# Re-spaced setup schedule: interval between the early x blocks and delay between a tile and its evacuation

A Trainium2 kernel in raw Bass, reviewed for correctness before it was run.

## The reference

~~~python
import numpy as np
import jax
import jax.numpy as jnp
def _softmax(x, axis=-1):
    return jax.nn.softmax(x, axis=axis)
def _gelu(x):
    return jax.nn.gelu(x, approximate=True)
def _silu(x):
    return jax.nn.silu(x)
def _sigmoid(x):
    return jax.nn.sigmoid(x)
def _layernorm(x, axis=-1, eps=1e-05):
    m = jnp.mean(x, axis=axis, keepdims=True)
    v = jnp.var(x, axis=axis, keepdims=True)
    return (x - m) / jnp.sqrt(v + eps)
def _scatter_add(tgt, idx, src, axis=0):
    return tgt.at[idx].add(src)
def _segment_sum(src, seg, n):
    return jax.ops.segment_sum(src, seg, n)
kernel_name = 'mk_cond_resid_d2_seqx_r2_108ed7'
def setup_inputs(seed: int=0):
    np.random.seed(seed)
    _w = jnp.asarray
    def _rec_inputs():
        import jax
        import jax.numpy as jnp
        _rk = jax.random.key(seed)
        x = -7.109e-05 + 0.9999 * jax.random.normal(jax.random.fold_in(_rk, 1), (8, 512, 2048), jnp.float32)
        _lenS = 512 - jax.random.randint(jax.random.fold_in(_rk, 7), (8,), 0, max(1, 512 // 4) + 1, jnp.int32)
        _lenS2 = 512 - jax.random.randint(jax.random.fold_in(_rk, 8), (8,), 0, max(1, 512 // 4) + 1, jnp.int32)
        itok_B_4_50 = jax.random.randint(jax.random.fold_in(_rk, 11), (8,), 4, 51, jnp.int32)
        condB_scale = 0.000342416 + 0.0128191 * jax.random.normal(jax.random.fold_in(_rk, 12), (8,), jnp.float32)
        itok_Bx4096x4096_0_255 = jax.random.randint(jax.random.fold_in(_rk, 13), (8, 2048, 2048), 0, 128, jnp.int32)
        condB_wscale = jax.random.uniform(jax.random.fold_in(_rk, 14), (8,), jnp.float32, 0.0, 0.00091742)
        itok_Bx4096_0_255 = jax.random.randint(jax.random.fold_in(_rk, 16), (8, 2048), 0, 128, jnp.int32)
        condB_bscale = jax.random.uniform(jax.random.fold_in(_rk, 17), (8,), jnp.float32, 0.0, 0.000800939)
        return (x, itok_B_4_50, condB_scale, itok_Bx4096x4096_0_255, condB_wscale, itok_Bx4096_0_255, condB_bscale, _lenS)
    x, itok_B_4_50, condB_scale, itok_Bx4096x4096_0_255, condB_wscale, itok_Bx4096_0_255, condB_bscale, _lenS = _rec_inputs()
    def _L0_cond_setup():
        import jax, jax.numpy as jnp
        import numpy as np
        RANK = 16
        ALPHA = 16.0
        SCALING = ALPHA / RANK
        key = jax.random.key(seed)
        k1, k2, k3, k4 = jax.random.split(key, 4)
        batch, n_tok, d_in, d_out, n_adapters, rank = (8, 1024, 2048, 2048, 64, RANK)
        x = jax.random.normal(k1, (batch, n_tok, d_in), dtype=jnp.float32)
        A = jax.random.normal(k2, (n_adapters, d_out, rank), dtype=jnp.float32) * 0.02
        B = jax.random.normal(k3, (n_adapters, rank, d_in), dtype=jnp.float32)
        adapter_ids = jax.random.randint(k4, (batch,), 0, n_adapters, dtype=jnp.int32)
        return {'x': x, 'A': A, 'B': B, 'adapter_ids': adapter_ids}
    _L0_cond_all = _L0_cond_setup()
    _L0_cond_in = {k: v for k, v in _L0_cond_all.items() if k in ('A', 'B')}
    del _L0_cond_all
    def _L1_cond_setup():
        import jax, jax.numpy as jnp
        import numpy as np
        key = jax.random.key(seed)
        ks = jax.random.split(key, 10)
        N, OUT, IN = (8, 2048, 2048)
        B, S = (8, 1024)
        return {'x': jax.random.normal(ks[0], (B, S, IN), dtype=jnp.float32), 'weight': jax.random.normal(ks[1], (OUT, IN), dtype=jnp.float32) * 0.02, 'bias': jax.random.normal(ks[2], (OUT,), dtype=jnp.float32) * 0.02, 'scale': jax.random.normal(ks[3], (N,), dtype=jnp.float32) * 0.01, 'wq': jax.random.randint(ks[4], (N, OUT, IN), 0, 128, dtype=jnp.int32), 'wscale': jax.random.uniform(ks[5], (N,), dtype=jnp.float32) * 0.001, 'wzp': jax.random.randint(ks[6], (N,), 0, 128, dtype=jnp.int32), 'bq': jax.random.randint(ks[7], (N, OUT), 0, 128, dtype=jnp.int32), 'bscale': jax.random.uniform(ks[8], (N,), dtype=jnp.float32) * 0.001, 'bzp': jax.random.randint(ks[9], (N,), 0, 128, dtype=jnp.int32)}
    _L1_cond_all = _L1_cond_setup()
    _L1_cond_in = {k: v for k, v in _L1_cond_all.items() if k in ('weight', 'bias')}
    del _L1_cond_all
    return {'x': x, 'itok_B_4_50': itok_B_4_50, 'condB_scale': condB_scale, 'itok_Bx4096x4096_0_255': itok_Bx4096x4096_0_255, 'condB_wscale': condB_wscale, 'itok_Bx4096_0_255': itok_Bx4096_0_255, 'condB_bscale': condB_bscale, '_lenS': _lenS, 'L0_cond_A': _L0_cond_in['A'], 'L0_cond_B': _L0_cond_in['B'], 'L1_cond_weight': _L1_cond_in['weight'], 'L1_cond_bias': _L1_cond_in['bias']}
def reference(x, itok_B_4_50, condB_scale, itok_Bx4096x4096_0_255, condB_wscale, itok_Bx4096_0_255, condB_bscale, _lenS, L0_cond_A, L0_cond_B, L1_cond_weight, L1_cond_bias):
    import jax
    import jax.numpy as jnp
    def _L0_cond_ref(x, A, B, adapter_ids):
        import jax, jax.numpy as jnp
        import numpy as np
        RANK = 16
        ALPHA = 16.0
        SCALING = ALPHA / RANK
        B_req = B[adapter_ids]
        A_req = A[adapter_ids]
        Bx = jnp.einsum('bni,bri->bnr', x, B_req)
        out = jnp.einsum('bnr,bor->bno', Bx, A_req)
        return out * SCALING
    def _L1_cond_ref(x, weight, bias, scale, wq, wscale, wzp, bq, bscale, bzp):
        import jax, jax.numpy as jnp
        import numpy as np
        f32 = jnp.float32
        dW = jnp.einsum('i,ijk->jk', scale * wscale, wq.astype(f32)) + jnp.dot(scale, wzp.astype(f32))
        W = weight + dW
        db = jnp.einsum('i,ij->j', scale * bscale, bq.astype(f32)) + jnp.dot(scale, bzp.astype(f32))
        b = bias + db
        return jnp.einsum('bsi,oi->bso', x, W) + b
    x = x + _L0_cond_ref(x, L0_cond_A, L0_cond_B, itok_B_4_50)
    x = x + _L1_cond_ref(x, L1_cond_weight, L1_cond_bias, condB_scale, itok_Bx4096x4096_0_255, condB_wscale, _lenS, itok_Bx4096_0_255, condB_bscale, _lenS)
    return x
_drawn_inputs = setup_inputs
def setup_inputs(seed=0):
    import zlib
    import numpy as np
    out = dict(_drawn_inputs(seed))
    spreads = {}
    factors = {'condB_wscale': 64.0, 'condB_bscale': 200.0, 'L1_cond_bias': 200.0}
    for name, (base, spread) in spreads.items():
        noise = np.random.default_rng([zlib.crc32(name.encode()), seed]).standard_normal(out[name].shape)
        drawn = base * np.exp(spread * noise) if base else spread * noise
        out[name] = jnp.asarray(drawn.astype(out[name].dtype))
    for name, factor in factors.items():
        out[name] = (out[name] * factor).astype(out[name].dtype)
    return out
~~~

## The kernel before

This version passed the check below.

Parts that the change does not touch are left out, as marked.

~~~python
def build_program(nc, x, ids, scale, wq, wscale, bq, bscale, zp, lora_a, lora_b, weight, bias, out):
    import concourse.bass as bass
    from concourse import mybir
    from contextlib import ExitStack
    F32, F32R, F16 = mybir.dt.float32, mybir.dt.float32r, mybir.dt.float16
    BF16, I32 = mybir.dt.bfloat16, mybir.dt.int32
    ALU, ACT, AX = mybir.AluOpType, mybir.ActivationFunctionType, mybir.AxisListType
    P = 128
    BATCHES, SEQ, D = x.shape
    OUTS = weight.shape[0]
    ADAPTERS = wq.shape[0]
    RANK = lora_a.shape[2]
    KB = D // P
    BLOCKS = BATCHES * SEQ // P
    PER_BATCH = SEQ // P
    HALF = OUTS // 2
    TILE = 512
    ROWS = HALF // P
    PIECE = 1024
    PIECES = D // PIECE * ADAPTERS
    WQ_SLOTS = 4
    GROUP = 4
    GROUPS = KB // GROUP
    TR_BANKS, ACC_BANKS = 4, 2
    GP = 256
    FIRST = 8
    STEPS = HALF // GP
    STACK = 4 * RANK + 2
    EXP_MASK = 0x7F800000
    SCALE_BITS, INV_BITS = float((2 * 127 + 14) << 23), float((2 * 127) << 23)
    MAX_BITS, MIN_BITS = float(253 << 23), float(1 << 23)
    x_v = x.rearrange("b (t p) i -> (b t) p i", p=P)
    out_v = out.rearrange("b (t p) o -> (b t) p o", p=P)
    w_v = weight.rearrange("(r p) i -> r p i", p=P)
    wq_v = wq.rearrange("a (r p) i -> a r p i", p=P)
    a_v = lora_a.rearrange("n (k p) r -> n p k r", p=P)
    g_dram = nc.dram_tensor("g_stack", (BATCHES, 4 * RANK, OUTS), F32).ap()
    gb_dram = nc.dram_tensor("bias_stack", (2, OUTS), F32).ap()
    KEPT = 3 * BLOCKS // 4
    xt_dram = nc.dram_tensor("xt_parts", (KEPT, P, 2 * KB * P), F16).ap()
    tt_dram = nc.dram_tensor("t_stack", (KEPT, STACK, P), F32).ap()
    bt_dram = nc.dram_tensor("b_parts", (BATCHES, P, KB * 2 * RANK), F16).ap()
    a_dram = nc.dram_tensor("a_parts", (P, 2 * KB * P), F16).ap()
    ctx = ExitStack()
    with ctx:
        def sb(name, shape, dt):
            return ctx.enter_context(nc.sbuf_tensor(name, shape, dt))
        def sem(name):
            return ctx.enter_context(nc.semaphore(name))
        vt0 = sb("vt0", [P, 2, KB, HALF], F16)
        half1 = sb("half1", [P, 2 * KB * HALF], F16)
        vt1 = half1[:].rearrange("p (s k o) -> p s k o", s=2, k=KB)
        vt = [vt0, vt1]
        space = half1[:].bitcast(F32)
        a_nat = space[:, 0:D].rearrange("p (k c) -> p k c", k=KB)
        a_abs = space[:, D:2 * D].rearrange("p (k c) -> p k c", k=KB)
        b_nat = space[:, 2 * D:3 * D]
        bt_all = half1[:, 6 * D:8 * D].rearrange("p (b k c) -> p b k c", b=BATCHES, k=KB)
        x_nat = sb("x_nat", [P, D], F32)
        xt = sb("xt", [P, 2, 2, KB, P], F16)
        xt_more = half1[:, 0:12 * D].rearrange("p (b s k c) -> p b s k c", b=6, s=2, k=KB)
        xt_first = [xt[:, 0], xt[:, 1]] + [xt_more[:, i] for i in (4, 5, 3, 2, 1, 0)]
        x_places = [x_nat[:], space[:, 5 * D:6 * D], x_nat[:], space[:, 0:D]]
        x_places += [x_nat[:], space[:, 0:D], x_nat[:], x_nat[:], x_nat[:]]
        X_OTHER = (1, 3, 5)
        v_other = space[:, 6 * D:7 * D]
        a_first = half1[:, 14 * D:16 * D].rearrange("p (s k c) -> p s k c", s=2, k=KB)
        wq_sb = sb("wq_sb", [P, WQ_SLOTS, PIECE], I32)
        a_again = wq_sb[:].rearrange("p s c -> p (s c)").bitcast(F16)[:, 0:2 * D].rearrange(
            "p (s k c) -> p s k c", s=2, k=KB)
        v_nat = sb("v_nat", [P, D], F32)
        junk = sb("junk", [P, PIECE], BF16)
        g_f = sb("g_f", [P, GP], F32)
        g_hi = sb("g_hi", [P, GP], F32R)
        g_lo = sb("g_lo", [P, GP], F32R)
        g_st = sb("g_st", [STACK, OUTS], F32R)
        v_inv = sb("v_inv", [P, OUTS], BF16)
        out_sb = sb("out_sb", [P, 2, TILE], F32)
        bt = sb("bt", [P, KB, 2 * RANK], F16)
        ident = sb("ident", [P, P], F32)
        ones = sb("ones", [P, P], F32)
        diag = sb("diag", [P, P], F32)
        t_lo = sb("t_lo", [P, RANK], F32)
        t_f = sb("t_f", [P, RANK], F32)
        t_st = sb("t_st", [P, STACK], F32R)
        t_t = sb("t_t", [STACK, FIRST, P], F32R)
        b_pair = sb("b_pair", [P, 2], F32R)
        b_row = sb("b_row", [2, P], F32R)
        ids_sb = sb("ids_sb", [1, BATCHES], I32)
        small = sb("small", [P, 4, ADAPTERS], F32)
        zp_i = sb("zp_i", [P, ADAPTERS], I32)
        bq_i = sb("bq_i", [P, P], I32)
        bq_f = sb("bq_f", [P, P], F32)
        bias_rows = sb("bias_rows", [OUTS // P, P], F32)
        coef = sb("coef", [P, 2, ADAPTERS], F32)
        zprod = sb("zprod", [P, ADAPTERS], F32)
        c0 = sb("c0", [P, 1], F32)
        b_col = sb("b_col", [P, OUTS // P], F32)
        sums = sb("sums", [P, 8], F32)
        tot = sb("tot", [P, 1], F32)
        bits = sb("bits", [P, 1], F32)
        x_sc = sb("x_sc", [P, FIRST, 2], F32)
        x_inv = sb("x_inv", [P, KEPT], F32)
        v_sc = sb("v_sc", [P, 3], F32)
        a_sc = sb("a_sc", [P, 2], F32)
        b_sc = sb("b_sc", [P, 2], F32)
        b_tmp = sb("b_tmp", [P, 1], F32)
        acc = [ctx.enter_context(nc.psum_tensor(f"acc{i}", [P, TILE], F32)) for i in range(ACC_BANKS)]
        tr = [ctx.enter_context(nc.psum_tensor(f"tr{i}", [P, TILE], F32)) for i in range(TR_BANKS)]
        g_ps = ctx.enter_context(nc.psum_tensor("g_ps", [P, TILE], F32))
        misc = ctx.enter_context(nc.psum_tensor("misc", [P, TILE], F32))
        t_ps = misc[:, 0:2 * RANK]
        tt_ps = misc[0:STACK, 32:160]
        asum_ps = misc[:, 416:417]
        inv_ps, brow_ps = g_ps[:, 0:128], g_ps[0:2, 128:256]
        bq_ps, bias_ps, abc_ps = g_ps[:, 0:128], g_ps[:, 128:144], g_ps[:, 256:384]
        ids_in, small_in, a_in, b_in, w_in = map(sem, ("ids_in", "small_in", "a_in", "b_in", "w_in"))
        x_in, x_in_other = map(sem, ("x_in", "x_in_other"))
        wq_in = [sem(f"wq_in{s}") for s in range(WQ_SLOTS)]
        ident_ok, coef_ok, bq_ok, bqt_ok = map(sem, ("ident_ok", "coef_ok", "bq_ok", "bqt_ok"))
        b_abs, b_scale, b_scaled = map(sem, ("b_abs", "b_scale", "b_scaled"))
        a_absd, a_sum, a_diag, a_bc, a_scaled, a_hi, a_lo = map(
            sem, ("a_absd", "a_sum", "a_diag", "a_bc", "a_scaled", "a_hi", "a_lo"))
        bt_out, bt_in, a_out, a_back = map(sem, ("bt_out", "bt_in", "a_out", "a_back"))
        wq_used, v_sum, v_abs, v_scale, v_scaled, v_diag, v_bc, v_row, gb_out = map(
            sem, ("wq_used", "v_sum", "v_abs", "v_scale", "v_scaled", "v_diag", "v_bc", "v_row", "gb_out"))
        x_abs, x_scale, x_scaled = map(sem, ("x_abs", "x_scale", "x_scaled"))
        tr_done, hi_done, tr_free = map(sem, ("tr_done", "hi_done", "tr_free"))
        t_done, t_split, tt_done, tt_ok = map(sem, ("t_done", "t_split", "tt_done", "tt_ok"))
        g_done, g_free, g_ok, g_out = map(sem, ("g_done", "g_free", "g_ok", "g_out"))
        gs_first = sem("gs_first")
        gs_in = [sem(f"gs_in{c}") for c in range(OUTS // TILE)]
        tile_done, acc_free, out_ready = map(sem, ("tile_done", "acc_free", "out_ready"))
        first_kept = sem("first_kept")
        kept = [sem("kept0"), sem("kept1")]
        back_in = [sem("back_in0"), sem("back_in1")]
        out_free = [sem("out_free0"), sem("out_free1")]
        SETUP_GROUPS = GROUPS * (1 + FIRST + 1 + ROWS)
        NB = BATCHES // 2
        X_EVERY, TILE_EVERY, TILE_START, EVAC = 8, 4, 17, 5
        first_steps = [(1, "b_abs", 0), (3.5, "b_scale", 0), (4, "b_turn", 0), (8, "b_lo", 0), (8.5, "b_out", 0),
                       (9.5, "a_abs", 0), (10, "a_sum", 0), (12.5, "a_scale", 0), (13, "a_spread", 0),
                       (14.5, "a_scaled", 0), (16.5, "a_hi", 0), (20.5, "a_lo", 0), (22, "a_out", 0)]
        def x_at(q):
            return 9 + X_EVERY * q
        for r in range(ROWS):
            end = (r + 1) * PIECES
            first_steps += [(r * PIECES + n, "terms", (r, n)) for n in range(0, PIECES, 2)]
            first_steps += [(end + 0.5, "v_abs", r), (end + 3, "v_scale", r), (end + 3.1, "v_turn", r),
                            (end + 7.5, "v_lo", r), (end + 8, "v_spread", r), (end + 8.2, "v_rows", r)]
        for q in range(FIRST + 1):
            at = x_at(q) if q < FIRST else 152
            first_steps += [(at, "x_abs", q), (at + 2.5, "x_scale", q), (at + 3, "x_turn", q),
                            (at + 7.5, "x_lo", q)]
            if q < FIRST:
                first_steps += [(at + 8, "t", q), (at + 10, "t_parts", q), (at + 11, "tt", q)]
        first_steps += [(130 + 2 * q, "keep", q) for q in range(FIRST)]
        for step in range(STEPS):
            end = 2 * (step + 1) * PIECES
            first_steps += [(end + 8.9, "g", step), (end + 14, "g_parts", step), (end + 15, "g_store", step)]
        at = 0
        for n in range(STEPS * FIRST):
            step, q = n // FIRST, n % FIRST
            at = max(at + TILE_EVERY, 2 * (step + 1) * PIECES + TILE_START, x_at(q) + 12)
            first_steps += [(at, "tile", n), (at + EVAC, "evacuate", n)]
        first_steps = [(kind, i) for _, kind, i in sorted(first_steps, key=lambda s: s[0])]
        first_group, count = {}, 0
        for kind, i in first_steps:
            if kind in ("b_turn", "x_turn", "v_turn"):
                first_group[kind, i] = count
                count += GROUPS
        assert count == SETUP_GROUPS
        class Phase:
            def __init__(self, first, batches, chunks, before, rows):
                self.first, self.batches, self.chunks, self.rows = first, batches, chunks, rows
                self.c = len(chunks)
                if self.c == 2:
                    self.at = {(0, 12): "x", (1, 2): "x", (1, 6): "x", (1, 10): "x"}
                else:
                    self.at = {(1, 4): "x", (1, 12): "x", (2, 4): "x", (2, 12): "x"}
                self.tiles = PER_BATCH * self.c
                self.groups = PER_BATCH * GROUPS + rows * GROUPS
                self.q0, self.n0, self.g0, self.s0, self.l0 = before
            def after(self):
                return (self.q0 + self.batches * PER_BATCH, self.n0 + self.batches * self.tiles,
                        self.g0 + self.batches * self.groups, self.s0 + self.batches,
                        [n + self.batches * (c in self.chunks) for c, n in enumerate(self.l0)])
            def jobs(self, j, ci):
                at = dict(self.at)
                if self.rows and j % 2 == 1:
                    at = {(0, 12): "x", (1, 1): "x", (1, 3): "v", (1, 5): "v", (1, 6): "x", (1, 8): "v",
                          (1, 10): "x", (1, 12): "v"}
                found = []
                per_block = [self.per_block(i) for i in range(j)]
                base = sum(per_block)
                order = sorted(at.items())
                seen = {"x": 0, "v": 0}
                for n, ((c, k), kind) in enumerate(order):
                    if c == ci:
                        found.append((k, kind, seen[kind], base + n))
                    seen[kind] += 1
                return found
            def free_for_row(self, i):
                last = [g for j in range(2 * i) for ci in range(self.c) for _, kind, _, g in self.jobs(j, ci)
                        if kind == "v"]
                if i == 0:
                    return self.free_for_row(2) - self.groups
                return max(last) + 1
            def per_block(self, j):
                return GROUPS * (2 if self.rows and j % 2 == 1 else 1)
        FB = FIRST // PER_BATCH
        p2 = Phase(FB, NB, (0, 1), (FIRST, STEPS * FIRST, SETUP_GROUPS, FB, [0] * len(gs_in)), 2)
        p3 = Phase(FB + NB, BATCHES - FB - NB, (0, 1, 2, 3), p2.after(), 0)
        p4 = Phase(0, FB + NB, (2, 3), p3.after(), 0)
        assert NB * p2.rows == ROWS
        block = ctx.enter_context(nc.Block())
        def group_view(bank):
            return bank[:].rearrange("p (m c) -> p m c", m=GROUP)
        def store_g(eng, piece):
            eng.wait_ge(g_ok, piece + 1)
            for dup in range(2):
                for part, src in enumerate((g_hi, g_lo)):
                    r0 = (2 * part + dup) * RANK
                    eng.dma_start(g_dram[:, r0:r0 + RANK, piece * GP:(piece + 1) * GP],
                                  src[:].bitcast(F32)).then_inc(g_out, 16)
        def first_tile(n):
            return n // FIRST, n % FIRST
        @block.sync
        def _(sp):
            AHEAD = 10
            def load_wq(r, pieces):
                for n in pieces:
                    a, h = n // 2, n % 2
                    if not (isinstance(r, int) and r * PIECES + n < WQ_SLOTS):
                        sp.wait_ge(wq_used, r * PIECES + n - WQ_SLOTS + 1)
                    sp.dma_start(wq_sb[:, n % WQ_SLOTS, :],
                                 wq_v[a, bass.ds(r, 1), :, h * PIECE:(h + 1) * PIECE].rearrange(
                                     "r p i -> (r p) i")).then_inc(wq_in[n % WQ_SLOTS], 16)
            def load_weight(r, v, free):
                if free is not None:
                    sp.wait_ge(tr_done, free)
                sp.dma_start(v, w_v[bass.ds(r, 1)].rearrange("r p i -> (r p) i")).then_inc(w_in, 16)
            load_weight(0, v_nat[:], None)
            load_wq(0, range(WQ_SLOTS))
            sp.dma_start(ids_sb[:], ids.rearrange("(a b) -> a b", a=1)).then_inc(ids_in, 16)
            sp.wait_ge(ids_in, 16)
            for b in range(BATCHES):
                n = sp.value_load(ids_sb[0:1, b:b + 1], min_val=0, max_val=lora_a.shape[0] - 1)
                sp.dma_start(b_nat[b * RANK:(b + 1) * RANK, :],
                             lora_b[bass.ds(n, 1)].rearrange("n r i -> (n r) i")).then_inc(b_in, 16)
                sp.dma_start(a_nat[:, :, b * RANK:(b + 1) * RANK],
                             a_v[bass.ds(n, 1)].rearrange("n p k r -> (n p) k r")).then_inc(a_in, 16)
            for r in range(ROWS):
                load_wq(r, range(WQ_SLOTS if r == 0 else 0, AHEAD))
                if r < ROWS - 1:
                    load_weight(r + 1, v_nat[:] if r % 2 else v_other,
                                first_group["v_turn", r - 1] + GROUPS if r else None)
                load_wq(r, range(AHEAD, PIECES))
            with sp.Fori(0, p2.batches) as it:
                for i in range(2):
                    r = ROWS + it * 2 + i
                    load_wq(r, range(WQ_SLOTS))
                    load_weight(r, v_nat[:], p2.g0 + it * p2.groups + p2.free_for_row(i))
                    load_wq(r, range(WQ_SLOTS, PIECES))
            sp.wait_ge(wq_used, 2 * ROWS * PIECES)
            sp.dma_start(wq_sb[:].rearrange("p s c -> p (s c)").bitcast(F16)[:, 0:2 * D],
                         a_dram).then_inc(a_back, 16)
            for piece in range(STEPS, 2 * STEPS):
                store_g(sp, piece)
            sp.wait_ge(g_out, 16 * 4 * OUTS // GP)
            for slot in range(2):
                sp.wait_ge(kept[slot], 32 * (1 + p2.batches * PER_BATCH // 2))
            with sp.Fori(0, p4.batches) as it:
                for j in range(PER_BATCH):
                    sp.wait_ge(tile_done, p4.n0 + it * p4.tiles + (j - 1) * p4.c + 1)
                    blk = bass.ds((it + p4.first) * PER_BATCH + j, 1)
                    sp.dma_start(xt[:, j % 2].rearrange("p s k c -> p (s k c)"),
                                 xt_dram[blk].rearrange("b p c -> (b p) c")).then_inc(back_in[j % 2], 16)
                    sp.dma_start(t_t[:, j % 2, :].bitcast(F32),
                                 tt_dram[blk].rearrange("b p c -> (b p) c")).then_inc(back_in[j % 2], 16)
        @block.gpsimd
        def _(pool):
            pool.memset(ones[:], 1.0).then_inc(tile_done, 1)
            pool.memset(ident[:], 0.0).then_inc(ident_ok, 1)
            pool.wait_ge(ident_ok, 1)
            pool.affine_select(out=ident[:], in_=ident[:], compare_op=ALU.not_equal, fill=1.0, base=0,
                               pattern=[[-1, P]], channel_multiplier=1).then_inc(ident_ok, 1)
            bt_flat = bt[:].rearrange("p k c -> p (k c)")
            def load_bt(b):
                pool.dma_start(bt_flat, bt_dram[bass.ds(b, 1)].rearrange("b p c -> (b p) c")).then_inc(bt_in, 16)
            pool.wait_ge(bt_out, 16)
            load_bt(0)
            pool.wait_ge(t_done, PER_BATCH)
            load_bt(1)
            def load_first_stacks(step):
                cols = slice(step * GP, (step + 1) * GP)
                pool.wait_ge(g_out, 16 * 4 * (step + 1))
                pool.wait_ge(gb_out, 16 * 2 * (step + 1))
                for b in range(FB):
                    to = slice(b * HALF + step * GP, b * HALF + (step + 1) * GP)
                    pool.dma_start(g_st[0:4 * RANK, to].bitcast(F32), g_dram[b, :, cols]).then_inc(gs_first, 16)
                    pool.dma_start(g_st[4 * RANK:STACK, to].bitcast(F32), gb_dram[:, cols]).then_inc(gs_first, 16)
            def store_tile(dst, n, parity, cols):
                own = out_sb[:, parity, 0:cols.stop - cols.start]
                pool.wait_ge(acc_free, n + ACC_BANKS + 1)
                pool.tensor_tensor(own, own, v_inv[:, cols], ALU.mult).then_inc(out_ready, 1)
                pool.wait_ge(out_ready, n + 1)
                pool.dma_start(dst, own).then_inc(out_free[parity], 16)
            load_first_stacks(0)
            for n in range(STEPS * FIRST):
                step, q = first_tile(n)
                if n == PER_BATCH:
                    pool.wait_ge(t_done, 2 * PER_BATCH)
                    load_bt(2)
                if q == FIRST - 2 and step < STEPS - 1:
                    load_first_stacks(step + 1)
                cols = slice(step * GP, (step + 1) * GP)
                store_tile(out_v[q, :, cols], n, n % 2, cols)
            def stacks_ready(ph):
                pool.wait_ge(g_out, 16 * 4 * ((ph.chunks[-1] + 1) * TILE // GP))
                pool.wait_ge(gb_out, 16 * (ph.chunks[-1] + 1) * TILE // P)
            def batch(ph, it, more):
                b = it + ph.first
                n = ph.n0 + it * ph.tiles
                pool.wait_ge(tile_done, n + 1)
                for c in ph.chunks:
                    cols = slice(c * TILE, (c + 1) * TILE)
                    pool.dma_start(g_st[0:4 * RANK, cols].bitcast(F32),
                                   g_dram[bass.ds(b, 1), :, cols].rearrange("b r o -> (b r) o")
                                   ).then_inc(gs_in[c], 16)
                    pool.dma_start(g_st[4 * RANK:STACK, cols].bitcast(F32), gb_dram[:, cols]
                                   ).then_inc(gs_in[c], 16)
                for j in range(PER_BATCH):
                    for ci, c in enumerate(ph.chunks):
                        t = j * ph.c + ci
                        cols = slice(c * TILE, (c + 1) * TILE)
                        store_tile(out_v[bass.ds(b * PER_BATCH + j, 1), :, cols].rearrange("t p o -> (t p) o"),
                                   n + t, t % 2, cols)
                        if j == PER_BATCH - 1 and ci == 0 and more:
                            pool.wait_ge(t_done, ph.q0 + it * PER_BATCH + PER_BATCH)
# ... lines 341 to 863 left out
def kernel(x, itok_B_4_50, condB_scale, itok_Bx4096x4096_0_255, condB_wscale, itok_Bx4096_0_255,
# ... lines 865 to 875 left out
    for name, a in given.items():
        a = np.ascontiguousarray(a)
        arrays[f"in_{name}"] = a
        aps[name] = nc.dram_tensor(f"in_{name}", a.shape, mybir.dt.from_np(a.dtype), kind="ExternalInput").ap()
    aps["out"] = nc.dram_tensor("out_0", arrays["in_x"].shape, mybir.dt.float32, kind="ExternalOutput").ap()
# ... lines 881 to 884 left out
~~~

## The change

The setup phase merges the building of the corrected weight, the preparation of the first eight x blocks and the first output tiles into one list of timed steps, which is sorted and handed to the engines in order. The change brings successive x blocks closer together, 7 units apart instead of 8, so that their transposes and splits finish earlier. It also places each tile's evacuation 7 units after its matmuls instead of 5, so that the evacuating engine reaches the step when the result is ready and does not stall ahead of other work.

~~~diff
--- before.py
+++ after.py
@@ -136,9 +136,9 @@
         back_in = [sem("back_in0"), sem("back_in1")]
         out_free = [sem("out_free0"), sem("out_free1")]
         SETUP_GROUPS = GROUPS * (1 + FIRST + 1 + ROWS)
         NB = BATCHES // 2
-        X_EVERY, TILE_EVERY, TILE_START, EVAC = 8, 4, 17, 5
+        X_EVERY, TILE_EVERY, TILE_START, EVAC = 7, 4, 17, 7
         first_steps = [(1, "b_abs", 0), (3.5, "b_scale", 0), (4, "b_turn", 0), (8, "b_lo", 0), (8.5, "b_out", 0),
                        (9.5, "a_abs", 0), (10, "a_sum", 0), (12.5, "a_scale", 0), (13, "a_spread", 0),
                        (14.5, "a_scaled", 0), (16.5, "a_hi", 0), (20.5, "a_lo", 0), (22, "a_out", 0)]
         def x_at(q):
~~~

## The check

The check is the build for the chip, then a run in the instruction-level simulator with its race detector on. The run must end, and the outputs must be finite and agree with the reference within bounds. The ways it can end:

A. it passes
B. a data race: two accesses to the same memory (SBUF, PSUM or DRAM) that nothing orders, a PSUM bank conflict among them
C. a semaphore race: a wait that different increments can meet, or an increment or clear that is not ordered with a wait and can change what the wait sees
D. deadlock or hang: instructions wait on each other for ever, whether the build finds the cycle, the simulator stops, or the run times out
E. NaN or inf turns up in an output or on the way
F. wrong values: finite, but they differ from the reference by more than the check allows
G. a read of memory that was never written or still holds another tile's data, or an access out of bounds
H. the build refuses the kernel: no space, an operand or instruction that the hardware rules do not allow, or a check of the builder such as low-precision accumulation
I. the chip stops the program with an error

## The review, before the run

The changed constants affect only the sort keys of `first_steps`. The engine bodies are left out, so this review takes each engine to walk that list in order. The names support this: `tr_done`, `hi_done`, `tr_free`, and `first_group`, which numbers transpose groups in list order.

**Accumulator banks and EVAC: safe.** Tiles are at least 4 units apart. Evacuation of tile n falls at t+7 and tile n+2 at t+8 or later. With `ACC_BANKS = 2`, each bank is emptied in the list before it is reused.

**`out_sb`: safe.** The list still evacuates tiles in order. `store_tile` still waits for `acc_free` at n + 3 and raises `out_free[parity]`.

**First stacks: safe.** The pool waits for `g_out` of step 1 before it stores tile 6. `g_store` for step 1 is at 79, and the evacuation of tile 8, which needs that slot, is at 88.

**Tile against x block: safe.** A tile starts no earlier than `x_at(q) + 12`, and `tt` is at +11.

**Group count: safe.** It stays 4 × 18 = 72, so `assert count == SETUP_GROUPS` holds.

**Statistics: probably safe.** `x_abs(1)`/`x_scale(1)` and `v_abs(0)`/`v_scale(0)` already interleaved before, at 17, 19.5, 16.5 and 19. Their scratch is therefore likely already separate, or kept in order by waits and drains.

**Transpose banks `tr`: least trusted.** D = 2048, so KB = 16, GROUP = 4 and GROUPS = 4. One group is 4 × 128 fp32 columns, a full bank. A single `x_turn` or `v_turn` therefore fills all four of `TR_BANKS`. The next turn cannot begin until the matching `lo` step has released banks through `tr_free`. The order of the turns must then equal the order of the `lo` steps.

Before the change, around row 0:
- `v_turn(0)` is at 16 + 3.1 = 19.1 and `x_turn(1)` at 17 + 3 = 20.
- `v_lo(0)` is at 23.5 and `x_lo(1)` at 24.5.
- Both pairs have v first, so the order is consistent.

After the change, `x_at(1) = 16`, which equals `end` for r = 0:
- `x_turn(1)` is at 19 and `v_turn(0)` at 19.1, so x comes first.
- `x_lo(1)` is at 16 + 7.5 = 23.5 and `v_lo(0)` is also at 16 + 7.5 = 23.5, an exact tie.
- `sorted(..., key=lambda s: s[0])` is stable. The row loop appends its steps before the x loop does, so `v_lo(0)` comes first.

The turns now run x, v and the low parts run v, x. With b_turn as groups 0–3 and x_turn(0) as 4–7, `x_turn(1)` owns groups 8–11 and `v_turn(0)` owns 12–15. TensorE fills the four banks with 8–11, then needs `tr_free` for group 8 before it writes group 12.

The engine that runs the low parts reaches `v_lo(0)` first and waits for the high part of group 12. That high part needs the transpose TensorE is holding back. Only `x_lo(1)`, which is next in the same engine's queue, would release group 8. Nothing breaks this cycle.

Other neighbouring pairs keep their order:
- `x_turn(3)` 33, `v_turn(1)` 35.1, `x_lo(3)` 37.5, `v_lo(1)` 39.5.
- `v_turn(2)` 51.1, `x_turn(6)` 54, `v_lo(2)` 55.5, `x_lo(6)` 58.5.

Row 0 is the only inversion, and one is enough. It comes before the first tile at 49, so no output would yet have been written.

**Races before that point: none found.** Up to 23.5 the moved steps are those of x block 1 and `x_abs(2)`, now at 23. `x_abs(1)` at 16 now precedes `x_lo(0)` at 16.5, but x block 1 is in `space[:, 5 * D:6 * D]` and block 0 is in `x_nat`.

**Numerics, shapes and dtypes:** untouched.

The remaining doubt is whether a hidden body releases the banks in some other way.

A 4%, B 3%, C 1%, D 89%, E 0.5%, F 1%, G 1%, H 0.5%, I 0%.

Forecast: D.

## The result

The version deadlocked.

~~~text
DeadlockException: Deadlock detected!
simulate(): machine quiescent with 55 timeline(s) still parked — deadlock:
  core 0 I-1456: parked on SemWait { wait: SyncWait { sync_type: semaphore, id: 141, ant_name: Some("tr_done"), wait_mode: sem_ge_imm, wait_value: Some(13), wait_reg: None }, receive_overhead_ns: 8 }
  core 0 I-1458: parked on DeviceAcquire { device: Engine { engine: Activation, component: WAIT_STAGE }, role: OTHER, parts: DeviceParts { mask: 65535, mode: 0 } }
  core 0 I-1460: parked on DeviceAcquire { device: Engine { engine: Activation, component: WAIT_STAGE }, role: OTHER, parts: DeviceParts { mask: 65535, mode: 0 } }
  core 0 I-1462: parked on DeviceAcquire { device: Engine { engine: Activation, component: WAIT_STAGE }, role: OTHER, parts: DeviceParts { mask: 65535, mode: 0 } }
  core 0 I-1464: parked on DeviceAcquire { device: Engine { engine: Activation, component: WAIT_STAGE }, role: OTHER, parts: DeviceParts { mask: 65535, mode: 0 } }
  core 0 I-1466: parked on DeviceAcquire { device: Engine { engine: Activation, component: WAIT_STAGE }, role: OTHER, parts: DeviceParts { mask: 65535, mode: 0 } }
  core 0 I-225: parked on SemWait { wait: SyncWait { sync_type: semaphore, id: 141, ant_name: Some("tr_done"), wait_mode: sem_ge_imm, wait_value: Some(16), wait_reg: None }, receive_overhead_ns: 0 }
  core 0 I-2815: parked on SemWait { wait: SyncWait { sync_type: semaphore, id: 142, ant_name: Some("hi_done"), wait_mode: sem_ge_imm, wait_value: Some(13), wait_reg: None }, receive_overhead_ns: 7 }
  core 0 I-2817: parked on DeviceAcquire { device: Engine { engine: DVE, component: WAIT_STAGE }, role: OTHER, parts: DeviceParts { mask: 65535, mode: 0 } }
  core 0 I-2819: parked on DeviceAcquire { device: Engine { engine: DVE, component: WAIT_STAGE }, role: OTHER, parts: DeviceParts { mask: 65535, mode: 0 } }
  core 0 I-2821: parked on DeviceAcquire { device: Engine { engine: DVE, component: WAIT_STAGE }, role: OTHER, parts: DeviceParts { mask: 65535, mode: 0 } }
  core 0 I-2823: parked on DeviceAcquire { device: Engine { engine: DVE, component: WAIT_STAGE }, role: OTHER, parts: DeviceParts { mask: 65535, mode: 0 } }
  core 0 I-2825: parked on DeviceAcquire { device: Engine { engine: DVE, component: WAIT_STAGE }, role: OTHER, parts: DeviceParts { mask: 65535, mode: 0 } }
  core 0 I-2827: parked on DeviceAcquire { device: Engine { engine: DVE, component: WAIT_STAGE }, role: OTHER, parts: DeviceParts { mask: 65535, mode: 0 } }
[cut]
~~~

## The repair

A later version passed the same check. Against the failing version:

~~~diff
--- before.py
+++ after.py
@@ -131,19 +131,19 @@
         gs_first = sem("gs_first")
         gs_in = [sem(f"gs_in{c}") for c in range(OUTS // TILE)]
         tile_done, acc_free, out_ready = map(sem, ("tile_done", "acc_free", "out_ready"))
         first_kept = sem("first_kept")
         kept = [sem("kept0"), sem("kept1")]
         back_in = [sem("back_in0"), sem("back_in1")]
         out_free = [sem("out_free0"), sem("out_free1")]
         SETUP_GROUPS = GROUPS * (1 + FIRST + 1 + ROWS)
         NB = BATCHES // 2
-        X_EVERY, TILE_EVERY, TILE_START, EVAC = 7, 4, 17, 7
+        X_EVERY, TILE_EVERY, TILE_START, EVAC = 8, 4, 15, 6
         first_steps = [(1, "b_abs", 0), (3.5, "b_scale", 0), (4, "b_turn", 0), (8, "b_lo", 0), (8.5, "b_out", 0),
                        (9.5, "a_abs", 0), (10, "a_sum", 0), (12.5, "a_scale", 0), (13, "a_spread", 0),
                        (14.5, "a_scaled", 0), (16.5, "a_hi", 0), (20.5, "a_lo", 0), (22, "a_out", 0)]
         def x_at(q):
             return 9 + X_EVERY * q
         for r in range(ROWS):
             end = (r + 1) * PIECES
             first_steps += [(r * PIECES + n, "terms", (r, n)) for n in range(0, PIECES, 2)]
             first_steps += [(end + 0.5, "v_abs", r), (end + 3, "v_scale", r), (end + 3.1, "v_turn", r),
~~~

## Why

The fault is the new value of `X_EVERY` in `X_EVERY, TILE_EVERY, TILE_START, EVAC = 7, 4, 17, 7`. It puts two transpose jobs into `first_steps` in one order and their low-part steps in the opposite order.

**The keys.** `PIECES` is 2 × 8 = 16, so row 0 has `end` = 16. With `X_EVERY` = 7, `x_at(1)` is also 16.

| Step | X_EVERY 8 | X_EVERY 7 |
|---|---|---|
| `x_turn` 1 | 20 | 19 |
| `v_turn` 0 | 19.1 | 19.1 |
| `x_lo` 1 | 24.5 | 23.5 |
| `v_lo` 0 | 23.5 | 23.5 |

After the change `x_turn` comes first by 0.1, while the two low parts tie at 23.5. `sorted` is stable and the row loop appends before the x loop, so `v_lo` 0 is placed before `x_lo` 1.

**The groups.** `first_group` counts in list order: `b_turn` has groups 0–3, `x_turn` 0 has 4–7, `x_turn` 1 has 8–11 and `v_turn` 0 has 12–15. With `TR_BANKS` = 4, groups 8–11 fill every transpose bank.

**The cycle, in code order.**
- In the turn order, `x_turn` 1 stands before `v_turn` 0. Group 12 needs a bank that groups 8–11 hold.
- In the low-part order, `v_lo` 0 stands before `x_lo` 1. The step that would release those banks is behind one that needs group 12.

So the transposes of `v_turn` 0 wait for `x_lo` 1, which is queued behind `v_lo` 0, which waits for group 12.

**The message.** It shows a wait for `tr_done` at 13, followed by parked Activation instructions. That is the high part of group 12, the thirteenth group. It also shows a wait for `hi_done` at 13, followed by parked DVE instructions, which is the low part of the same group.

The wait for `tr_done` at 16 (I-225) equals the limit in `load_weight(r + 1, ...)` at r = 1: `first_group["v_turn", 0] + GROUPS` = 12 + 4. With `v_turn` first it would have been 12. That value supports the new order of groups.

**The repair.** `X_EVERY` = 8 removes the fault. `x_at(1)` is 17 again, so v precedes x in both the turns and the low parts. The same holds beside later rows: 35.1 before 36 and 39.5 before 40.5, then 51.1 before 52 and 55.5 before 56.5. This cures the order and does not merely silence the check.

`TILE_START` = 15 and `EVAC` = 6 have nothing to do with it. They move only tiles and evacuations, and the first tile of the failing version had key 49, well after 23.5.

A candidate that keeps 7 would make the two turns tie as well, by using `end + 3` for `v_turn`, so that by the keys v comes first in both. Not run.

**Not settled.** The engine bodies are left out and the message is cut. TensorE's own wait, presumably on `tr_free`, is not seen. That the low part frees the bank is inferred from the names and the parked values. `X_EVERY` = 7 with `EVAC` = 5 was not run, though by the keys it has the same inversion.

## On a chip

The chip would hang too, because the cycle lies in the program's own order and needs no checker. The overview page of the Trainium skill says the engines run separate instruction streams that synchronize only through semaphores, and its PSUM page says the VectorE queue is strict FIFO, so the work parked on `hi_done` cannot be passed by the later step that frees a bank. No chip run is shown.

## The review in hindsight

The review named the fault and the right letter. What decided it was computing the sort keys for row 0 and x block 1. It found "The turns now run x, v and the low parts run v, x", including the exact tie at 23.5 and the stable sort that breaks it. It then linked the order to storage: one turn is four groups and `TR_BANKS` is four.

Its forecast that the low-part engine "waits for the high part of group 12" matches the parked waits at 13 on `tr_done` and `hi_done`.

It also compared neighbouring pairs at rows 1 and 2 and confined the inversion to row 0. It could have noted that the limit in `load_weight` for row 2 moves from 12 to 16; the message shows a `tr_done` wait at 16. That omission does not touch the conclusion.

## What to carry to other kernels

When one sorted list of timed steps drives several engines, a change of spacing can be a change of program order. Recompute the keys of every producing and releasing step for jobs that share a pool of banks, and check that both kinds of step run in the same job order. Where one job fills the whole pool, a single inversion can stop the machine. Treat equal keys as a decision, since a stable sort settles them by the order in which the lists were appended.
